# A change to a kernel

A Trainium2 kernel in Tile for eight cores. Each change is traced through the code before it is run; then its result is given, and at the end why.

## The inputs

From the reference program:

~~~python
kernel_name = 'mk_flamingo_gated_d1_seqx_r8_89dc6f'
~~~

The reference program's inputs, by name, type and shape, before any split over the cores:

~~~text
x: bfloat16 [8, 100, 256]
ctx_2048: bfloat16 [8, 1444, 256]
g_xattn: bfloat16 [1]
g_ffn: bfloat16 [1]
L0_xattn_Wq: bfloat16 [256, 2048]
L0_xattn_Wk: bfloat16 [256, 2048]
L0_xattn_Wv: bfloat16 [256, 2048]
L0_xattn_Wo: bfloat16 [2048, 256]
L0_ffn_gate_w: bfloat16 [64, 256]
L0_ffn_w_gate: bfloat16 [64, 176, 256]
L0_ffn_w_up: bfloat16 [64, 176, 256]
L0_ffn_w_down: bfloat16 [64, 256, 176]
L0_ffn_sh_gate: bfloat16 [352, 256]
L0_ffn_sh_up: bfloat16 [352, 256]
L0_ffn_sh_down: bfloat16 [256, 352]
~~~

## The kernel

This version passes the check below.

~~~python
import concourse.bass as bass
import concourse.tile as tile
from concourse import mybir
from concourse.masks import make_identity
F32 = mybir.dt.float32
BF16 = mybir.dt.bfloat16
ACT = mybir.ActivationFunctionType
ALU = mybir.AluOpType
AX = mybir.AxisListType
CORES = ("core_a", "core_b", "hbm")
S, D, NK, H, HD = 100, 256, 1444, 16, 128
E, F, EL, FS = 64, 176, 8, 352
CAP = 150
KT = 12
KLAST = NK - 11 * 128
GH = 4
GN = GH * S
FT = EL * F // 128
LO, HI = 1e-18, 1e18
SPLIT = ((0, 64), (64, 36))
def input_shard_spec():
    return {
        "x": (CORES, None, None),
        "ctx_2048": (CORES, None, None),
        "L0_ffn_w_gate": (CORES, None, None),
        "L0_ffn_w_up": (CORES, None, None),
        "L0_ffn_w_down": (CORES, None, None),
    }
def kernel(tc, ins, outs):
    nc = tc.nc
    out = outs[0]
    with (
        tc.sbuf_pool(name="big", bufs=1) as big,
        tc.sbuf_pool(name="work", bufs=2) as work,
        tc.psum_pool(name="ps_s", bufs=4) as ps_s,
        tc.psum_pool(name="ps_o", bufs=1) as ps_o,
        tc.psum_pool(name="ps_m", bufs=2) as ps_m,
    ):
        x_sb = big.tile([S, D], BF16, name="x_sb")
        ctx = big.tile([128, KT, D], BF16, name="ctx")
        ctx_d = ins["ctx_2048"][0]
        wq = [big.tile([128, 2, 512], BF16, name=f"wq{g}") for g in range(4)]
        wk = [big.tile([128, 2, 512], BF16, name=f"wk{g}") for g in range(4)]
        wv = big.tile([128, 2, H * HD], BF16, name="wv")
        wo = big.tile([128, H, D], BF16, name="wo")
        wq_d = ins["L0_xattn_Wq"][:, :].rearrange("(k p) n -> p k n", p=128)
        wk_d = ins["L0_xattn_Wk"][:, :].rearrange("(k p) n -> p k n", p=128)
        wv_d = ins["L0_xattn_Wv"][:, :].rearrange("(k p) n -> p k n", p=128)
        wo_d = ins["L0_xattn_Wo"][:, :].rearrange("(h p) n -> p h n", p=128)
        def cols(g):
            return slice(g * 512, (g + 1) * 512)
        def ctx_load(eng, a, b):
            eng.dma_start(ctx[:, a:b, :], ctx_d[a * 128 : b * 128, :].rearrange("(k p) d -> p k d", p=128))
        ones = big.tile([128, 512], BF16, name="ones")
        nc.vector.memset(ones[:], 1.0)
        nc.sync.dma_start(x_sb[:], ins["x"][0])
        nc.scalar.dma_start(wk[0][:], wk_d[:, :, cols(0)])
        nc.sync.dma_start(wq[0][:], wq_d[:, :, cols(0)])
        ctx_load(nc.scalar, 0, 4)
        ctx_load(nc.sync, 4, 8)
        ctx_load(nc.sync, 8, 11)
        nc.sync.dma_start(ctx[0:KLAST, 11, :], ctx_d[11 * 128 : NK, :])
        for g in range(1, 4):
            nc.sync.dma_start(wk[g][:], wk_d[:, :, cols(g)])
            nc.sync.dma_start(wq[g][:], wq_d[:, :, cols(g)])
            if g == 1:
                gsc = big.tile([128, 2], BF16, name="gsc")
                nc.sync.dma_start(gsc[:, 0:1], ins["g_xattn"][:].unsqueeze(0).to_broadcast([128, 1]))
                nc.sync.dma_start(gsc[:, 1:2], ins["g_ffn"][:].unsqueeze(0).to_broadcast([128, 1]))
                nc.sync.dma_start(wv[:, :, 0:1024], wv_d[:, :, 0:1024])
                nc.sync.dma_start(wo[:, 0:8, :], wo_d[:, 0:8, :])
        nc.sync.dma_start(wv[:, :, 1024:2048], wv_d[:, :, 1024:2048])
        nc.sync.dma_start(wo[:, 8:16, :], wo_d[:, 8:16, :])
        gw = big.tile([E, D], BF16, name="gw")
        nc.sync.dma_start(gw[:], ins["L0_ffn_gate_w"][:, :])
        wg = big.tile([128, FT, D], BF16, name="wg")
        wu = big.tile([128, FT, D], BF16, name="wu")
        wd = big.tile([128, 2, EL * F], BF16, name="wd")
        nc.sync.dma_start(
            wg[:], ins["L0_ffn_w_gate"][:, :, :].rearrange("e f d -> (e f) d").rearrange("(p t) d -> p t d", t=FT)
        )
        nc.sync.dma_start(
            wu[:], ins["L0_ffn_w_up"][:, :, :].rearrange("e f d -> (e f) d").rearrange("(p t) d -> p t d", t=FT)
        )
        for m in range(2):
            nc.sync.dma_start(
                wd[:, m, :].rearrange("p (e f) -> p e f", e=EL),
                ins["L0_ffn_w_down"][:, m * 128 : (m + 1) * 128, :].rearrange("e p f -> p e f"),
            )
        shg = big.tile([128, 3, D], BF16, name="shg")
        shu = big.tile([128, 3, D], BF16, name="shu")
        shd = big.tile([128, 2, FS], BF16, name="shd")
        for t, nm in ((shg, "L0_ffn_sh_gate"), (shu, "L0_ffn_sh_up")):
            nc.sync.dma_start(t[:, 0:2, :], ins[nm][0:256, :].rearrange("(k p) d -> p k d", p=128))
            nc.sync.dma_start(t[0:96, 2, :], ins[nm][256:352, :])
        nc.sync.dma_start(shd[:], ins["L0_ffn_sh_down"][:, :].rearrange("(k p) f -> p k f", p=128))
        mhalf = big.tile([S, 1], F32, name="mhalf")
        nc.gpsimd.memset(mhalf[:], -0.5)
        idf = big.tile([128, 128], F32, name="idf")
        make_identity(nc, idf[:])
        idb = big.tile([128, 128], BF16, name="idb")
        nc.vector.tensor_copy(idb[:], idf[:])
        onef = big.tile([128, 1], F32, name="onef")
        nc.vector.memset(onef[:], 1.0)
        pre = big.tile([1, 1], F32, name="pre")
        nc.scalar.activation(pre[:], onef[0:1, :], ACT.Exp)
        ctxT = big.tile([128, 2, NK], BF16, name="ctxT")
        qkT = big.tile([128, 2, H * S], BF16, name="qkT")
        wgT = big.tile([128, 2, EL * F], BF16, name="wgT")
        wuT = big.tile([128, 2, EL * F], BF16, name="wuT")
        wdT = big.tile([128, FT, D], BF16, name="wdT")
        shgT = big.tile([128, 2, FS], BF16, name="shgT")
        shuT = big.tile([128, 2, FS], BF16, name="shuT")
        shdT = big.tile([128, 3, D], BF16, name="shdT")
        gwT = big.tile([128, 2, E], F32, name="gwT")
        xT_all = big.tile([128, 8, 2 * S], BF16, name="xT_all")
        w_all = big.tile([EL, 8, S], BF16, name="w_all")
        y_all = [big.tile([128, 8, 2 * n], BF16, name=f"y_all{i}") for i, (_, n) in enumerate(SPLIT)]
        fin_all = big.tile([S, 8, D], BF16, name="fin_all")
        xT_own = big.tile([128, 2 * S], BF16, name="xT_own")
        wT_own = big.tile([E, S], BF16, name="wT_own")
        y_own = [big.tile([128, 8, 2 * n], BF16, name=f"y_own{i}") for i, (_, n) in enumerate(SPLIT)]
        fin_own = big.tile([S, D], BF16, name="fin_own")
        x1 = big.tile([S, D], F32, name="x1")
        lall = big.tile([S, H], F32, name="lall")
        rall = big.tile([S, H], F32, name="rall")
        wba = [big.tile([128, 8 * n], BF16, name=f"wba{i}") for i, (_, n) in enumerate(SPLIT)]
        wkT = [big.tile([128, GH, D], BF16, name=f"wkT{i}") for i in range(2)]
        pbuf = [big.tile([128, KT, GN], BF16, name=f"pbuf{i}") for i in range(2)]
        def layernorm(src, dst):
            st = work.tile([S, 6], F32, name="bnst")
            mv = work.tile([S, 2], F32, name="bnmv")
            rs = work.tile([S, 1], F32, name="bnrs")
            nc.vector.bn_stats(st[:], src)
            nc.vector.bn_aggr(mv[:], st[:])
            nc.vector.tensor_scalar(rs[:], mv[:, 1:2], 1e-5, None, ALU.add)
            nc.gpsimd.tensor_tensor(rs[:], rs[:], mhalf[:], ALU.pow)
            nc.vector.tensor_scalar(dst, src, mv[:, 0:1], rs[:], ALU.subtract, ALU.mult)
        def mtile(shape, dt, name):
            return ps_m.tile(shape, dt, name=name, tag="m")
        def stile(shape, dt, name):
            return ps_s.tile(shape, dt, name=name, tag="s")
        cc_cm = tc.collective(
            replica_groups=[list(range(8))],
            shared_outs=[xT_all[:], w_all[:], y_all[0][:], y_all[1][:], fin_all[:]],
            sems=6,
        )
        cpv, cps = nc.vector.tensor_copy, nc.scalar.copy
        PEONLY = {mybir.EngineType.PE}
        with cc_cm as cc:
            xn = big.tile([S, D], BF16, name="xn")
            layernorm(x_sb[:], xn[:])
            for p in pbuf:
                nc.gpsimd.memset(p[32:64, 11, :], 0.0)
                nc.gpsimd.memset(p[64:128, 11, :], 0.0)
            emat = big.tile([EL, 128], BF16, name="emat")
            nc.gpsimd.memset(emat[:], 1.0)
            nc.gpsimd.affine_select(
                out=emat[:], in_=emat[:], pattern=[[1, 128]], compare_op=ALU.is_ge, fill=0.0, base=0,
                channel_multiplier=-16,
            )
            nc.gpsimd.affine_select(
                out=emat[:], in_=emat[:], pattern=[[-1, 128]], compare_op=ALU.is_ge, fill=0.0, base=15,
                channel_multiplier=16,
            )
            one8 = big.tile([EL, 8 * S], F32, name="one8")
            nc.gpsimd.memset(one8[:], 1.0)
            tg = big.tile([128, 2], F32, name="tg")
            xnT = big.tile([128, 2, S], BF16, name="xnT")
            qT = [None] * 4
            def warm(n):
                for _ in range(n):
                    pt = stile([128, 512], F32, "pwarm")
                    nc.tensor.matmul(pt[:], ones[:, 0:128], ones[:], start=True, stop=True)
            def xn_tr():
                pt = mtile([128, 2, 128], BF16, "ptx")
                for k in range(2):
                    nc.tensor.transpose(pt[:, k, 0:S], xn[:, k * 128 : (k + 1) * 128], idb[0:S, 0:S])
                cpv(xnT[:], pt[:, :, 0:S])
            def prep_w(g, cp=cpv):
                pw = mtile([128, 8, 128], BF16, "pw")
                for j in range(GH):
                    for k in range(2):
                        nc.tensor.transpose(pw[:, j * 2 + k, :], wk[g][:, k, j * HD : (j + 1) * HD], idb[:])
                cp(wkT[g % 2][:], pw[:].rearrange("p (j k) d -> p j (k d)", k=2))
            def prep_q(g):
                pq = mtile([128, GN], F32, "pq")
                for j in range(GH):
                    for k in range(2):
                        nc.tensor.matmul(
                            pq[:, j * S : (j + 1) * S], wq[g][:, k, j * HD : (j + 1) * HD], xnT[:, k, :],
                            start=(k == 0), stop=(k == 1),
                        )
                qT[g] = work.tile([128, GN], BF16, name="qT")
                cpv(qT[g][:], pq[:])
            def prep_k(g, k, cp=cpv):
                pk = mtile([128, GN], F32, "pk")
                for j in range(GH):
                    nc.tensor.matmul(
                        pk[:, j * S : (j + 1) * S], wkT[g % 2][:, j, k * 128 : (k + 1) * 128],
                        qT[g][:, j * S : (j + 1) * S], start=True, stop=True,
                    )
                cp(qkT[:, k, g * GN : (g + 1) * GN], pk[:])
            def ctx_tr(c, cp):
                pt = stile([128, 8, 128], BF16, "ptc")
                for j in range(4):
                    kt = c * 4 + j
                    r = 128 if kt < 11 else KLAST
                    for k in range(2):
                        nc.tensor.transpose(
                            pt[:, k * 4 + j, 0:r], ctx[0:r, kt, k * 128 : (k + 1) * 128], idb[0:r, 0:r]
                        )
                n = min(NK, (c + 1) * 512) - c * 512
                cp(
                    ctxT[:, :, c * 512 : c * 512 + n],
                    pt[:].rearrange("p (k j) c -> p k (j c)", k=2)[:, :, 0:n],
                )
            def score(g, kt):
                sc = stile([128, 512], F32, "sc")
                r = 128 if kt < 11 else KLAST
                for k in range(2):
                    nc.tensor.matmul(
                        sc[0:r, 0:GN], ctxT[:, k, kt * 128 : kt * 128 + r],
                        qkT[:, k, g * GN : (g + 1) * GN], start=(k == 0), stop=(k == 1),
                    )
                nc.scalar.activation(pbuf[g % 2][0:r, kt, :], sc[0:r, 0:GN], ACT.Exp, scale=HD**-0.5)
            ots = {}
            def pv(g, kt):
                if kt == 0:
                    ots[g] = [ps_o.tile([128, 512], F32, name=f"ot{m}") for m in range(2)]
                r = 128 if kt < 11 else KLAST
                for m in range(2):
                    nc.tensor.matmul(
                        ots[g][m][:, 0:GN], ctx[0:r, kt, m * 128 : (m + 1) * 128], pbuf[g % 2][0:r, kt, :],
                        start=(kt == 0), stop=(kt == KT - 1),
                    )
            s6s, rls, oTs, uTs = {}, {}, {}, {}
            def den_sum(g):
                p = pbuf[g % 2]
                s6 = work.tile([128, 6, GN], BF16, name="s6")
                nc.vector.tensor_add(s6[:], p[:, 0:6, :], p[:, 6:12, :])
                nc.vector.tensor_add(s6[:, 0:3, :], s6[:, 0:3, :], s6[:, 3:6, :])
                s6s[g] = s6
            def den_a(g):
                s6 = s6s[g]
                hs = slice(g * GH, (g + 1) * GH)
                pl = mtile([S, GH], F32, "pl")
                for j in range(GH):
                    for i in range(3):
                        nc.tensor.matmul(
                            pl[:, j : j + 1], s6[:, i, j * S : (j + 1) * S], ones[:, 0:1],
                            start=(i == 0), stop=(i == 2),
                        )
                cpv(lall[:, hs], pl[:])
                nc.vector.reciprocal(rall[:, hs], lall[:, hs])
            def den_b(g):
                hs = slice(g * GH, (g + 1) * GH)
                dg = work.tile([S, GH, S], BF16, name="dg")
                nc.vector.tensor_mul(
                    dg[:], idb[0:S, 0:S].unsqueeze(1).to_broadcast([S, GH, S]),
                    rall[:, hs].unsqueeze(2).to_broadcast([S, GH, S]),
                )
                pr = mtile([128, GN], F32, "pr")
                nc.tensor.matmul(
                    pr[:], ones[0:S, 0:128], dg[:].rearrange("p j q -> p (j q)"), start=True, stop=True
                )
                rls[g] = work.tile([128, GN], F32, name="rl")
                cps(rls[g][:], pr[:])
            def evict_o(g):
                oTs[g] = [work.tile([128, GN], BF16, name=f"oT{m}") for m in range(2)]
                cpv(oTs[g][0][:], ots[g][0][:, 0:GN])
                cps(oTs[g][1][:], ots[g][1][:, 0:GN])
            def u_mm(g):
                pu = mtile([128, GN], F32, "pu")
                for j in range(GH):
                    h = g * GH + j
                    for m in range(2):
                        nc.tensor.matmul(
                            pu[:, j * S : (j + 1) * S], wv[:, m, h * HD : (h + 1) * HD],
                            oTs[g][m][:, j * S : (j + 1) * S], start=(m == 0), stop=(m == 1),
                        )
                uTs[g] = work.tile([128, GN], BF16, name="uT")
                nc.vector.tensor_mul(uTs[g][:], pu[:], rls[g][:])
            def px_mm(g):
                px = mtile([S, D], F32, "px")
                for j in range(GH):
                    nc.tensor.matmul(
                        px[:], uTs[g][:, j * S : (j + 1) * S], wo[:, g * GH + j, :],
                        start=(j == 0), stop=(j == GH - 1),
                    )
                nc.vector.scalar_tensor_tensor(
                    x1[:], px[:], tg[0:S, 0:1], x_sb[:] if g == 0 else x1[:], ALU.mult, ALU.add
                )
            def tr_gu(src, dst, t0, cp):
                n = min(4, FT - t0)
                pt = stile([128, 2, 4, 128], BF16, "ptw")
                for j in range(n):
                    for k in range(2):
                        nc.tensor.transpose(pt[:, k, j, :], src[:, t0 + j, k * 128 : (k + 1) * 128], idb[:])
                cp(
                    dst[:, :, t0 * 128 : (t0 + n) * 128],
                    pt[:].rearrange("p k j c -> p k (j c)")[:, :, 0 : n * 128],
                )
            def tr_d(t0, cp):
                n = min(4, FT - t0)
                pt = stile([128, 4, 2, 128], BF16, "ptd")
                for j in range(n):
                    for k in range(2):
                        nc.tensor.transpose(
                            pt[:, j, k, :], wd[:, k, :].rearrange("p (c t) -> p c t", t=FT)[:, :, t0 + j], idb[:]
                        )
                cp(wdT[:, t0 : t0 + n, :], pt[:, 0:n, :, :].rearrange("p j k d -> p j (k d)"))
            def tr_sh(src, dst, cp):
                pt = stile([128, 2, 512], BF16, "pts")
                for j in range(3):
                    r = 128 if j < 2 else 96
                    for k in range(2):
                        nc.tensor.transpose(
                            pt[:, k, j * 128 : j * 128 + r], src[0:r, j, k * 128 : (k + 1) * 128], idb[0:r, 0:r]
                        )
                cp(dst[:], pt[:, :, 0:FS])
            def tr_shd(cp):
                pt = stile([128, 3, 256], BF16, "pts2")
                for j in range(3):
                    r = 128 if j < 2 else 96
                    for k in range(2):
                        nc.tensor.transpose(
                            pt[0:r, j, k * 128 : (k + 1) * 128], shd[:, k, j * 128 : j * 128 + r], idb[:]
                        )
                cp(shdT[:, 0:2, :], pt[:, 0:2, :])
                cp(shdT[0:96, 2, :], pt[0:96, 2, :])
            def tr_gw(cp):
                pg = mtile([128, 2, E], BF16, "pg")
                for k in range(2):
                    nc.tensor.transpose(pg[:, k, :], gw[:, k * 128 : (k + 1) * 128], idb[0:E, 0:E])
                cp(gwT[:], pg[:])
            with tc.manual_schedule(engines=PEONLY):
                warm(10)
                prep_w(0, cps)
                ctx_tr(0, cps)
                xn_tr()
                prep_q(0)
                ctx_tr(1, cps)
                prep_k(0, 0)
                prep_k(0, 1)
                for kt in range(4):
                    score(0, kt)
                ctx_tr(2, cpv)
                nc.scalar.activation(tg[:], gsc[:], ACT.Tanh)
                prep_w(1)
                score(0, 4)
                score(0, 5)
                prep_q(1)
                score(0, 6)
                score(0, 7)
                score(0, 8)
                prep_k(1, 0)
                score(0, 9)
                prep_k(1, 1)
                score(0, 10)
                score(0, 11)
                for g in range(4):
                    for i in range(6):
                        if g < 3:
                            score(g + 1, 2 * i)
                            score(g + 1, 2 * i + 1)
                        if i == 0:
                            den_sum(g)
                            if g > 0:
                                u_mm(g - 1)
                        pv(g, 2 * i)
                        pv(g, 2 * i + 1)
                        if i == 0 and g < 2:
                            prep_w(g + 2)
                        if i == 1 and g > 0:
                            px_mm(g - 1)
                        if i == 2:
                            if g < 2:
                                prep_q(g + 2)
                            den_a(g)
                        if i == 3:
                            if g < 2:
                                prep_k(g + 2, 0)
                            den_b(g)
                        if i == 4 and g < 2:
                            prep_k(g + 2, 1)
                        if g == 3 and i == 3:
                            ok = work.tile([S, H], F32, name="ok")
                            cnt = work.tile([S, 1], F32, name="cnt")
                            nc.vector.tensor_scalar(ok[:], lall[:], LO, None, ALU.is_ge)
                            nc.vector.scalar_tensor_tensor(
                                ok[:], lall[:], HI, ok[:], ALU.is_le, ALU.mult, accum_out=cnt[:]
                            )
                            pc = mtile([1, 1], F32, "pc")
                            nc.tensor.matmul(pc[:], cnt[:], onef[0:S, :], start=True, stop=True)
                            flag = work.tile([1, 1], mybir.dt.int32, name="flag")
                            nc.vector.tensor_scalar(flag[:], pc[:], -1.0, float(S * H), ALU.mult, ALU.add)
                    evict_o(g)
                tr_gw(cps)
                tr_gu(wg, wgT, 0, cps)
                u_mm(3)
                tr_gu(wg, wgT, 4, cps)
                px_mm(3)
                tr_gu(wg, wgT, 8, cps)
                fv = nc.values_load(flag[:], min_val=0, max_val=S * H)
                with tc.If(fv > 0):
                    cpv(x1[:], x_sb[:])
                    with tc.For_i(0, H, 1) as h:
                        srow = work.tile([S, 3, 482], F32, name="srow", bufs=1)
                        prow = work.tile([S, NK], BF16, name="prow", bufs=1)
                        mx = work.tile([S, 4], F32, name="mx")
                        for c in range(3):
                            w = 482 if c < 2 else NK - 964
                            sc = stile([128, 512], F32, "scx")
                            for k in range(2):
                                nc.tensor.matmul(
                                    sc[0:S, 0:w], qkT[:, k, bass.ds(h * S, S)],
                                    ctxT[:, k, c * 482 : c * 482 + w], start=(k == 0), stop=(k == 1),
                                )
                            cpv(srow[:, c, 0:w], sc[0:S, 0:w])
                        sflat = srow[:].rearrange("p c n -> p (c n)")[:, 0:NK]
                        nc.vector.reduce_max(mx[:, 0:1], sflat, axis=AX.X)
                        nc.vector.tensor_scalar(mx[:, 1:2], mx[:, 0:1], -(HD**-0.5), None, ALU.mult)
                        nc.scalar.activation(
                            prow[:], sflat, ACT.Exp, scale=HD**-0.5, bias=mx[:, 1:2], accum_out=mx[:, 2:3]
                        )
                        nc.vector.reciprocal(mx[:, 3:4], mx[:, 2:3])
                        px_ = pbuf[0]
                        for k0 in range(0, KT, 6):
                            pt = stile([128, 8, 128], BF16, "ptp")
                            for kt in range(k0, k0 + 6):
                                r = 128 if kt < 11 else KLAST
                                nc.tensor.transpose(
                                    pt[0:r, kt - k0, 0:S], prow[:, kt * 128 : kt * 128 + r], idb[0:S, 0:S]
                                )
                            n = 6 if k0 == 0 else 5
                            cpv(px_[:, k0 : k0 + n, 0:S], pt[:, 0:n, 0:S])
                            if n == 5:
                                cpv(px_[0:KLAST, 11, 0:S], pt[0:KLAST, 5, 0:S])
                        oT = work.tile([128, 2, S], BF16, name="oTx", bufs=1)
                        for m in range(2):
                            po = mtile([128, S], F32, "pox")
                            for kt in range(KT):
                                r = 128 if kt < 11 else KLAST
                                nc.tensor.matmul(
                                    po[:], ctx[0:r, kt, m * 128 : (m + 1) * 128], px_[0:r, kt, 0:S],
                                    start=(kt == 0), stop=(kt == KT - 1),
                                )
                            cpv(oT[:, m, :], po[:])
                        pu = mtile([128, S], F32, "pux")
                        for m in range(2):
                            nc.tensor.matmul(
                                pu[:], wv[:, m, bass.ds(h * HD, HD)], oT[:, m, :], start=(m == 0), stop=(m == 1)
                            )
                        uT = work.tile([128, S], BF16, name="uTx", bufs=1)
                        cpv(uT[:], pu[:])
                        px = mtile([S, D], F32, "pxz")
                        nc.tensor.matmul(px[:], uT[:], wo[:, bass.ds(h, 1), :], start=True, stop=True)
                        dx = work.tile([S, D], F32, name="dxx", bufs=1)
                        nc.vector.tensor_scalar(dx[:], px[:], mx[:, 3:4], tg[0:S, 0:1], ALU.mult, ALU.mult)
                        nc.vector.tensor_add(x1[:], x1[:], dx[:])
                xn2 = big.tile([S, D], F32, name="xn2")
                layernorm(x1[:], xn2[:])
                tr_gu(wu, wuT, 0, cps)
                tr_gu(wu, wuT, 4, cps)
                xnf = big.tile([128, 2, S], F32, name="xnf")
                pt = mtile([128, 2, 128], F32, "ptx2")
                for k in range(2):
                    nc.tensor.transpose(pt[:, k, 0:S], xn2[:, k * 128 : (k + 1) * 128], idf[0:S, 0:S])
                cpv(xT_own[:].rearrange("p (k t) -> p k t", k=2), pt[:, :, 0:S])
                cpv(xnf[:], pt[:, :, 0:S])
                cc.remote_dma_broadcast_einops(
                    xT_all[:], xT_own[:], remote_sem=cc.sems[0], repeat="R p f -> S p R f"
                )
                plg = mtile([S, E], F32, "plg")
                for k in range(2):
                    nc.tensor.matmul(plg[:], xnf[:, k, :], gwT[:, k, :], start=(k == 0), stop=(k == 1))
                lg = big.tile([S, E], F32, name="lg")
                cpv(lg[:], plg[:])
                top = big.tile([S, 8], F32, name="top")
                nc.vector.max(top[:], lg[:])
                nmax = big.tile([S, 1], F32, name="nmax")
                nc.vector.tensor_scalar(nmax[:], top[:, 0:1], -1.0, None, ALU.mult)
                ex = big.tile([S, E], F32, name="ex")
                zs = big.tile([S, 1], F32, name="zs")
                nc.scalar.activation(ex[:], lg[:], ACT.Exp, bias=nmax[:], accum_out=zs[:])
                nc.vector.memset(top[:, 6:8], 3.0e38)
                rest = big.tile([S, E], F32, name="rest")
                nc.vector.match_replace(rest[:], top[:], lg[:], -3.0e38)
                msk = big.tile([S, E], F32, name="msk")
                nc.vector.tensor_tensor(msk[:], rest[:], lg[:], ALU.not_equal)
                em = big.tile([S, E], F32, name="em")
                ts = big.tile([S, 1], F32, name="ts")
                nc.vector.scalar_tensor_tensor(em[:], ex[:], 1.0, msk[:], ALU.mult, ALU.mult, accum_out=ts[:])
                den = big.tile([S, 1], F32, name="den")
                nc.vector.scalar_tensor_tensor(den[:], zs[:], 1e-20, ts[:], ALU.mult, ALU.add)
                rden = big.tile([S, 1], F32, name="rden")
                nc.vector.reciprocal(rden[:], den[:])
                wgt = big.tile([S, E], F32, name="wgt")
                nc.vector.tensor_scalar(wgt[:], em[:], rden[:], 1e-30, ALU.mult, ALU.max)
                nc.vector.tensor_mul(wgt[:], wgt[:], msk[:])
                tr_gu(wu, wuT, 8, cps)
                tr_d(0, cps)
                tr_d(4, cpv)
                tr_d(8, cpv)
                tr_sh(shg, shgT, cpv)
                tr_sh(shu, shuT, cpv)
                tr_shd(cpv)
                pwt = mtile([E, 128], F32, "pwt")
                nc.tensor.transpose(pwt[:, 0:S], wgt[:], idf[0:S, 0:S])
                cpv(wT_own[:], pwt[:, 0:S])
                cc.remote_dma_broadcast_einops(
                    w_all[:], wT_own[:], remote_sem=cc.sems[1], rearrange="R (S e) t -> S e R t"
                )
                hsh = big.tile([128, 3, S], BF16, name="hsh")
                def shared():
                    for j in range(3):
                        r = 128 if j < 2 else 96
                        pgu = mtile([128, 2, S], F32, "pgu")
                        for i, wt in enumerate((shgT, shuT)):
                            for k in range(2):
                                nc.tensor.matmul(
                                    pgu[0:r, i, :], wt[:, k, j * 128 : j * 128 + r], xT_own[:, k * S : (k + 1) * S],
                                    start=(k == 0), stop=(k == 1),
                                )
                        sg = work.tile([128, S], BF16, name="sgs")
                        nc.scalar.activation(sg[0:r, :], pgu[0:r, 0, :], ACT.Silu)
                        nc.vector.tensor_mul(hsh[0:r, j, :], pgu[0:r, 1, :], sg[0:r, :])
                cc.wait_inc(cc.sems[0], 16, acquire=[xT_all[:]])
                cc.wait_inc(cc.sems[1], 16, acquire=[w_all[:]])
                wfl = w_all[:].rearrange("e r t -> e (r t)")
                cum = big.tile([EL, 8, S], F32, name="cum")
                mk8 = big.tile([EL, 8 * S], F32, name="mk8")
                wkeep = [big.tile([EL, 8, n], BF16, name=f"wkeep{i}") for i, (_, n) in enumerate(SPLIT)]
                xv = xT_all[:].rearrange("p r (k t) -> p r k t", k=2)
                def v(ap):
                    return ap.rearrange("p (r t) -> p r t", r=8)
                h0a = [big.tile([128, FT, 8 * n], BF16, name=f"h0a{i}") for i, (_, n) in enumerate(SPLIT)]
                def gate_up(hf, ft):
                    t0, n = SPLIT[hf]
                    N = 8 * n
                    fs = slice(ft * 128, (ft + 1) * 128)
                    pg_ = stile([128, 512], F32, "pg_")
                    pu_ = stile([128, 512], F32, "pu_")
                    for dst, wt in ((pg_, wgT), (pu_, wuT)):
                        for k in range(2):
                            nc.tensor.matmul(
                                v(dst[:, 0:N]), wt[:, k, fs], xv[:, :, k, t0 : t0 + n],
                                start=(k == 0), stop=(k == 1),
                            )
                    sg = work.tile([128, 512], BF16, name="sg", bufs=3)
                    nc.scalar.activation(sg[:, 0:N], pg_[:, 0:N], ACT.Silu)
                    nc.vector.tensor_mul(h0a[hf][:, ft, :], pu_[:, 0:N], sg[:, 0:N])
                def weights_ready():
                    nc.vector.tensor_scalar(mk8[:], wfl, 0.0, None, ALU.is_gt)
                    nc.vector.tensor_tensor_scan(
                        cum[:].rearrange("e r t -> e (r t)"), one8[:], mk8[:], 0.0, ALU.mult, ALU.add
                    )
                    for hf, (t0, n) in enumerate(SPLIT):
                        nc.vector.scalar_tensor_tensor(
                            wkeep[hf][:], cum[:, :, t0 : t0 + n], float(CAP), w_all[:, :, t0 : t0 + n],
                            ALU.is_le, ALU.mult,
                        )
                        pb = mtile([128, 512], F32, "pb")
                        nc.tensor.matmul(
                            pb[:, 0 : 8 * n], emat[:], wkeep[hf][:].rearrange("e r t -> e (r t)"),
                            start=True, stop=True,
                        )
                        cps(wba[hf][:], pb[:, 0 : 8 * n])
                def down(hf):
                    t0, n = SPLIT[hf]
                    N = 8 * n
                    yps = [ps_o.tile([128, 512], F32, name=f"yps{m}", tag=f"ot{m}") for m in range(2)]
                    for ft in range(FT):
                        h1 = work.tile([128, 512], BF16, name="h1", bufs=3)
                        nc.vector.tensor_mul(h1[:, 0:N], h0a[hf][:, ft, :], wba[hf][:])
                        for m in range(2):
                            nc.tensor.matmul(
                                yps[m][:, 0:N], wdT[:, ft, m * 128 : (m + 1) * 128], h1[:, 0:N],
                                start=(ft == 0), stop=(ft == FT - 1),
                            )
                    yo = y_own[hf][:].rearrange("p r (m t) -> p r m t", m=2)
                    cpv(yo[:, :, 0, :], v(yps[0][:, 0:N]))
                    cps(yo[:, :, 1, :], v(yps[1][:, 0:N]))
                    cc.remote_dma_broadcast_einops(
                        y_all[hf][:], y_own[hf][:], remote_sem=cc.sems[2 + hf], rearrange="R p S f -> S p R f"
                    )
                accs = {}
                def acc_sh(hf):
                    t0, n = SPLIT[hf]
                    accs[hf] = mtile([S, D], F32, "acc")
                    for j in range(3):
                        r = 128 if j < 2 else 96
                        nc.tensor.matmul(
                            accs[hf][t0 : t0 + n, :], hsh[0:r, j, t0 : t0 + n], shdT[0:r, j, :],
                            start=(j == 0), stop=False,
                        )
                def acc_y(hf):
                    t0, n = SPLIT[hf]
                    acc = accs[hf]
                    cc.wait_inc(cc.sems[2 + hf], 16, acquire=[y_all[hf][:]])
                    yv = y_all[hf][:].rearrange("p r (m t) -> p r m t", m=2)
                    for r in range(8):
                        for m in range(2):
                            nc.tensor.matmul(
                                acc[t0 : t0 + n, m * 128 : (m + 1) * 128], yv[:, r, m, :], idb[:],
                                start=False, stop=(r == 7 and m == 1),
                            )
                    nc.vector.scalar_tensor_tensor(
                        fin_own[t0 : t0 + n, :], acc[t0 : t0 + n, :], tg[t0 : t0 + n, 1:2], x1[t0 : t0 + n, :],
                        ALU.mult, ALU.add,
                    )
                    cc.remote_dma_broadcast_einops(
                        fin_all[t0 : t0 + n, :, :], fin_own[t0 : t0 + n, :], remote_sem=cc.sems[4 + hf],
                        repeat="R p f -> S p R f",
                    )
                    cc.wait_inc(cc.sems[4 + hf], 16, acquire=[fin_all[t0 : t0 + n, :, :]])
                    nc.sync.dma_start(
                        out[:, t0 : t0 + n, :].rearrange("r p f -> p r f"), fin_all[t0 : t0 + n, :, :]
                    )
                for ft in range(FT):
                    gate_up(0, ft)
                    if ft == 5:
                        shared()
                weights_ready()
                down(0)
                for ft in range(FT):
                    gate_up(1, ft)
                    if ft == 4:
                        acc_sh(0)
                        acc_sh(1)
                down(1)
                acc_y(0)
                acc_y(1)
~~~

## The check

Each version is built for the chip and then run in the instruction-level simulator with its race detector on. The run must end, and the outputs must be finite and agree with the reference within bounds. A version can fail by a data race, a semaphore race, a deadlock, NaN or inf, wrong values, a read of memory that it has not written, or a refusal by the build. The simulator fills memory that was never written with NaN and refuses most reads of bytes that still belong to an earlier tile. Tile gives a tile its slot at its first write; tiles of one tag take their slots in the order in which the code first writes them, while other ready work may be reordered; a deadlock over slots is found when the kernel is built.

## Change 1, to the kernel above

~~~diff
--- before.py
+++ after.py
@@ -146,7 +146,7 @@
             sems=6,
         )
         cpv, cps = nc.vector.tensor_copy, nc.scalar.copy
-        PEONLY = {mybir.EngineType.PE}
+        ORDER = {mybir.EngineType.PE, mybir.EngineType.Activation, mybir.EngineType.DVE}
         with cc_cm as cc:
             xn = big.tile([S, D], BF16, name="xn")
             layernorm(x_sb[:], xn[:])
@@ -334,44 +334,45 @@
                 for k in range(2):
                     nc.tensor.transpose(pg[:, k, :], gw[:, k * 128 : (k + 1) * 128], idb[0:E, 0:E])
                 cp(gwT[:], pg[:])
-            with tc.manual_schedule(engines=PEONLY):
-                warm(10)
+            with tc.manual_schedule(engines=ORDER):
+                warm(6)
                 prep_w(0, cps)
-                ctx_tr(0, cps)
                 xn_tr()
                 prep_q(0)
-                ctx_tr(1, cps)
+                ctx_tr(0, cps)
                 prep_k(0, 0)
-                prep_k(0, 1)
+                prep_k(0, 1, cps)
                 for kt in range(4):
                     score(0, kt)
-                ctx_tr(2, cpv)
-                nc.scalar.activation(tg[:], gsc[:], ACT.Tanh)
+                    if kt == 1:
+                        ctx_tr(1, cpv)
                 prep_w(1)
                 score(0, 4)
                 score(0, 5)
-                prep_q(1)
+                ctx_tr(2, cpv)
                 score(0, 6)
                 score(0, 7)
+                prep_q(1)
                 score(0, 8)
+                score(0, 9)
                 prep_k(1, 0)
-                score(0, 9)
-                prep_k(1, 1)
                 score(0, 10)
                 score(0, 11)
+                prep_k(1, 1)
+                nc.scalar.activation(tg[:], gsc[:], ACT.Tanh)
                 for g in range(4):
                     for i in range(6):
                         if g < 3:
                             score(g + 1, 2 * i)
                             score(g + 1, 2 * i + 1)
-                        if i == 0:
-                            den_sum(g)
-                            if g > 0:
-                                u_mm(g - 1)
+                        if i == 0 and g > 0:
+                            u_mm(g - 1)
                         pv(g, 2 * i)
                         pv(g, 2 * i + 1)
-                        if i == 0 and g < 2:
-                            prep_w(g + 2)
+                        if i == 0:
+                            if g < 2:
+                                prep_w(g + 2)
+                            den_sum(g)
                         if i == 1 and g > 0:
                             px_mm(g - 1)
                         if i == 2:
@@ -489,6 +490,8 @@
                 nc.vector.match_replace(rest[:], top[:], lg[:], -3.0e38)
                 msk = big.tile([S, E], F32, name="msk")
                 nc.vector.tensor_tensor(msk[:], rest[:], lg[:], ALU.not_equal)
+                tr_gu(wu, wuT, 8, cps)
+                tr_d(0, cps)
                 em = big.tile([S, E], F32, name="em")
                 ts = big.tile([S, 1], F32, name="ts")
                 nc.vector.scalar_tensor_tensor(em[:], ex[:], 1.0, msk[:], ALU.mult, ALU.mult, accum_out=ts[:])
@@ -499,19 +502,14 @@
                 wgt = big.tile([S, E], F32, name="wgt")
                 nc.vector.tensor_scalar(wgt[:], em[:], rden[:], 1e-30, ALU.mult, ALU.max)
                 nc.vector.tensor_mul(wgt[:], wgt[:], msk[:])
-                tr_gu(wu, wuT, 8, cps)
-                tr_d(0, cps)
                 tr_d(4, cpv)
-                tr_d(8, cpv)
-                tr_sh(shg, shgT, cpv)
-                tr_sh(shu, shuT, cpv)
-                tr_shd(cpv)
-                pwt = mtile([E, 128], F32, "pwt")
-                nc.tensor.transpose(pwt[:, 0:S], wgt[:], idf[0:S, 0:S])
-                cpv(wT_own[:], pwt[:, 0:S])
-                cc.remote_dma_broadcast_einops(
-                    w_all[:], wT_own[:], remote_sem=cc.sems[1], rearrange="R (S e) t -> S e R t"
-                )
+                def route_send():
+                    pwt = mtile([E, 128], F32, "pwt")
+                    nc.tensor.transpose(pwt[:, 0:S], wgt[:], idf[0:S, 0:S])
+                    cpv(wT_own[:], pwt[:, 0:S])
+                    cc.remote_dma_broadcast_einops(
+                        w_all[:], wT_own[:], remote_sem=cc.sems[1], rearrange="R (S e) t -> S e R t"
+                    )
                 hsh = big.tile([128, 3, S], BF16, name="hsh")
                 def shared():
                     for j in range(3):
@@ -527,7 +525,6 @@
                         nc.scalar.activation(sg[0:r, :], pgu[0:r, 0, :], ACT.Silu)
                         nc.vector.tensor_mul(hsh[0:r, j, :], pgu[0:r, 1, :], sg[0:r, :])
                 cc.wait_inc(cc.sems[0], 16, acquire=[xT_all[:]])
-                cc.wait_inc(cc.sems[1], 16, acquire=[w_all[:]])
                 wfl = w_all[:].rearrange("e r t -> e (r t)")
                 cum = big.tile([EL, 8, S], F32, name="cum")
                 mk8 = big.tile([EL, 8 * S], F32, name="mk8")
@@ -551,16 +548,19 @@
                     sg = work.tile([128, 512], BF16, name="sg", bufs=3)
                     nc.scalar.activation(sg[:, 0:N], pg_[:, 0:N], ACT.Silu)
                     nc.vector.tensor_mul(h0a[hf][:, ft, :], pu_[:, 0:N], sg[:, 0:N])
-                def weights_ready():
-                    nc.vector.tensor_scalar(mk8[:], wfl, 0.0, None, ALU.is_gt)
+                def weights_mask():
+                    cc.wait_inc(cc.sems[1], 16, acquire=[w_all[:]])
+                    nc.gpsimd.tensor_scalar(mk8[:], wfl, 0.0, None, ALU.is_gt)
                     nc.vector.tensor_tensor_scan(
                         cum[:].rearrange("e r t -> e (r t)"), one8[:], mk8[:], 0.0, ALU.mult, ALU.add
                     )
                     for hf, (t0, n) in enumerate(SPLIT):
-                        nc.vector.scalar_tensor_tensor(
+                        nc.gpsimd.scalar_tensor_tensor(
                             wkeep[hf][:], cum[:, :, t0 : t0 + n], float(CAP), w_all[:, :, t0 : t0 + n],
                             ALU.is_le, ALU.mult,
                         )
+                def weights_spread():
+                    for hf, (t0, n) in enumerate(SPLIT):
                         pb = mtile([128, 512], F32, "pb")
                         nc.tensor.matmul(
                             pb[:, 0 : 8 * n], emat[:], wkeep[hf][:].rearrange("e r t -> e (r t)"),
@@ -620,13 +620,26 @@
                     )
                 for ft in range(FT):
                     gate_up(0, ft)
+                    if ft == 2:
+                        route_send()
+                    if ft == 3:
+                        tr_d(8, cps)
+                    if ft == 4:
+                        tr_sh(shg, shgT, cps)
                     if ft == 5:
-                        shared()
-                weights_ready()
+                        tr_sh(shu, shuT, cps)
+                    if ft == 6:
+                        weights_mask()
+                    if ft == 9:
+                        weights_spread()
                 down(0)
                 for ft in range(FT):
                     gate_up(1, ft)
-                    if ft == 4:
+                    if ft == 1:
+                        tr_shd(cps)
+                    if ft == 3:
+                        shared()
+                    if ft == 7:
                         acc_sh(0)
                         acc_sh(1)
                 down(1)
~~~

### Trace

1. The diff in order.
- `PEONLY` becomes `ORDER` = PE, Activation, DVE.
- `warm(10)` becomes `warm(6)`; the prologue is reordered: `ctx_tr(0)` after `prep_q(0)`, `ctx_tr(1, cpv)` inside the first scores, `ctx_tr(2, cpv)` after `score(0, 5)`, `prep_q(1)`/`prep_k(1, *)` later, Tanh to the end. Tags "s" and "m"; buffers `ctxT`, `qkT`, `wkT`, `tg`.
- Main loop: `den_sum(g)` moves behind `pv(g, 0)`, `pv(g, 1)` and `prep_w(g + 2)`. Buffers `pbuf`, `s6`.
- `tr_gu(wu, wuT, 8, cps)` and `tr_d(0, cps)` move up into routing; the routing transpose and send become `route_send()`.
- The wait on `cc.sems[1]` moves into `weights_mask`; two elementwise operations there go to GpSimd; the matmul part becomes `weights_spread`.
- In the expert loops `route_send`, `tr_d(8)`, `tr_sh`, `weights_mask`, `weights_spread`, `tr_shd`, `shared` and `acc_sh` get new places.

2. Extent of the manual block. `tr_gw(cps)`, the `tc.If` and both `gate_up` loops stand at the indentation of `with tc.manual_schedule`'s siblings or its body. `tr_gw(cps)` is at the `for g` level, inside the block, and `acc_y(1)` has that same indentation. So all three engines follow code order to the end. A cycle is then possible where a tile's first write needs a slot whose last reader is later in code.

3. Prologue data. Does any score read `ctxT` or `qkT` too early? `ctx_tr(0)` fills columns 0..511 before scores 0 to 3. `ctx_tr(1)` stands after score 1 and fills 512..1023 before `score(0, 4)`. `ctx_tr(2)` stands before `score(0, 6)` and fills 1024..1443: 3·128 + 36 = 420 columns, equal to `n` = 1444 − 1024. Score 8 starts at column 1024. Both halves of `qkT` group 0 come from `prep_k(0, 0)` and `prep_k(0, 1, cps)` before score 0; group 1 is finished by `prep_k(1, 1)` before the loop's first `score(1, 0)`. `xn_tr` precedes `prep_q(0)`. Every read follows its writer.

4. Slots of the prologue. Tag "s" has 4 slots; each `pwarm`, `ptc` and `sc` has its only readers inside the same call. Tag "m" has 2 and the same holds for `pw`, `ptx`, `pq`, `pk`. `qT` has 2: `qT[0]` is last read by `prep_k(0, 1)`, `qT[1]` by `prep_k(1, 1)`, both before `prep_q(2)` and `prep_q(3)`. No call holds a slot over another's need.

5. Tanh now last in the prologue: `tg` is first read in `px_mm(0)`, at g = 1, i = 1. It is written earlier in code, from `gsc` loaded by DMA.

6. Main loop. g = 0, i = 0: scores 1/0 and 1/1 write `pbuf[1]`; `pv(0, 0)` and `pv(0, 1)` read `pbuf[0]`; `prep_w(2)` overwrites `wkT[0]`, whose readers `prep_k(0, *)` are past; then `den_sum(0)` reads all of `pbuf[0]`. `den_a(0)` at i = 2 reads `s6`. g = 1: `score(2, 0)` overwrites `pbuf[0]`, after `den_sum(0)` and `pv(0, 11)` in code, so the tracked dependency points backwards. `u_mm(0)` uses `oTs[0]` from `evict_o(0)` and `rls[0]` from `den_b(0)`. g = 3: no scores; `u_mm(2)`, `den_sum(3)`, the flag at i = 3 after `den_b(3)`. The rows 36..127 of chunk 11 are zeroed by the GpSimd memsets before `den_sum`. The `ot` tiles have one slot each; `evict_o(g)` precedes `pv(g + 1, 0)`. Closed.

7. DVE and ACT order in `evict_o`, `den_b`, `u_mm`: DVE `dg` product, PE `pr`, ACT copy to `rl`, later DVE product. Every arrow goes forward in code, so three in-order queues cannot wait in a ring.

8. The `tc.If` part is a unit; its tiles and order are unchanged, and `flag` is written before `values_load`.

9. Routing. `tr_gu(wu, wuT, 8, cps)` writes columns 1024..1407 (n = 3), before any `gate_up`. `route_send` reads `wgt` from pool `big`, complete before the loop. `gate_up(0, 0..2)` precede it and need `xT_all` only, whose wait stays ahead of the loop.

10. Cross-core order. Is a core able to wait for something its peers send only after waiting on it? Each core sends `xT_own`, waits on `sems[0]`, computes, sends `wT_own` at ft = 2, then waits on `sems[1]` at ft = 6. The send of weights on a peer depends on the first exchange, which depends on no earlier `wait_inc`. The sequence 0, 1, 2, 3, 4, 5 of distinct semaphores has no cycle. Each is still raised by one broadcast per core and waited on once with 16. The engine that carries the wait is not printed; a send is always earlier in code than its wait.

11. `w_all` readers: `wfl` is only a view built earlier; the first true reads are in `weights_mask`, after its own `wait_inc(... acquire=[w_all[:]])`. The reads on GpSimd at `wfl` and `w_all[:, :, t0 : t0 + n]` are tile accesses after the acquire. No read is moved ahead of the wait.

12. GpSimd operands. `mk8` [8, 800] F32, `w_all` BF16, `cum` F32, `wkeep` BF16 are all SBUF, so the PSUM ban in the Trainium skill is not touched. Partitions 0..7 belong to Q7 core 0, so the skill's warning on consecutive Pool instructions across cores does not bite; the scan on DVE between them is a cross-engine dependency anyway. Is `scalar_tensor_tensor` with `is_le` and `mult` legal on GpSimd? The Trainium skill does not say; its arithmetic is the same, so only a build refusal remains possible.

13. `weights_spread` at ft = 9 makes two `pb` in tag "m", each read by `cps` at once; `wba[hf]` is complete before `down(0)`. `wdT` comes from `tr_d(0)`, `tr_d(4)` and `tr_d(8)` (ft = 3, 3 tiles, 8..10), all before `down(0)`.

14. Second loop: `tr_shd` at ft = 1, `shared` at ft = 3, `acc_sh` at ft = 7. `shgT`, `shuT` were written at ft = 4 and 5 of the first loop. `hsh` and `shdT` precede `acc_sh`; row ranges use `r` = 96 for the third part on both sides.

15. Tag "m" at the end: the three `pgu` are released inside `shared`, then the two `acc` tiles take both slots until `acc_y`. Does anything request "m" in between? `gate_up` uses "s", `down(1)` uses `ot0`/`ot1`, `acc_y` allocates none. So holding both slots blocks nobody; the open accumulations sit in separate banks.

16. Work tags: `sg` 3, `h1` 3, `sgs` 2, each consumed in its own call. No tile is new or larger, so space is unchanged. PSUM stays 4 + 2 + 2 = 8 banks.

17. Weighing. No race, early read, slot cycle or changed value appears. The riskiest new access is the GpSimd read of `w_all`, closed by the `cc.wait_inc(cc.sems[1], 16, acquire=[w_all[:]])` directly ahead of it. What is left is whether the build takes `scalar_tensor_tensor` on GpSimd, which stays open. The forecast is a pass.

Verdict before the run: it passes the check (chance of passing: 72 in 100).

### Result

The version was refused by the build.

~~~text
ValueError: I-1218: Engine Pool is invalid for TensorScalarPtr instruction. Must be DVE. A scalar_tensor_tensor runs only on the Vector engine (DVE), and the compiler refuses the program. Use nc.vector.scalar_tensor_tensor
~~~

## Trying a fix

Step 12 found this and left it open: the message says Engine Pool is invalid for `TensorScalarPtr` and must be DVE. It names no line, but the only `scalar_tensor_tensor` on GpSimd is the `wkeep[hf][:]` one in `weights_mask`. The repair puts that call on the Vector engine; the `mk8` `tensor_scalar` on GpSimd is another instruction and stays.

~~~diff
--- before.py
+++ after.py
@@ -556,5 +556,5 @@
                     )
                     for hf, (t0, n) in enumerate(SPLIT):
-                        nc.gpsimd.scalar_tensor_tensor(
+                        nc.vector.scalar_tensor_tensor(
                             wkeep[hf][:], cum[:, :, t0 : t0 + n], float(CAP), w_all[:, :, t0 : t0 + n],
                             ALU.is_le, ALU.mult,
~~~

The call returns to the engine that carried it before the change, with the same operands, so the named refusal goes. Its `cum` input comes from the scan directly ahead of it on the same queue, and `w_all` is acquired earlier, so no arrow turns backwards. The risk is a second fault behind the refusal: the `mk8` `tensor_scalar` with `is_gt` on GpSimd, or a wait ring among three ordered engines. Both look less likely than a pass. Chance of passing: 77 in 100.

The patched version passed the check.

The run confirms that with `wkeep` formed on `nc.vector` the build accepts the program and the check passes; it was not run on a chip. The patch cures the fault for the check and adds no ordering beyond the call's place in the DVE order. It gives up the GpSimd placement of one of the two moved operations. The `mk8` `tensor_scalar` stays on GpSimd, and no other call needs mending.

## Why change 1 failed

The rule that decides the case comes from the build's message: a `scalar_tensor_tensor` exists on the Vector engine only, so shapes, dtypes, memory space and order play no part. The call stands in a loop over the two entries of `SPLIT`, so both instructions it creates are illegal. Before the change, `weights_ready` formed `wkeep` through `nc.vector`, and that protected these lines.

On a chip. The build refuses this version, so no program exists and nothing reaches a chip.

The trace in hindsight. Step 12 met the fault without settling it. It asked whether `scalar_tensor_tensor` with `is_le` and `mult` is legal on GpSimd and kept the gap as a remaining risk; step 17 left it open and still forecast a pass. Memory space, partitions and core sharing were checked, but not whether Pool has the instruction. In the kernel before change 1, each `scalar_tensor_tensor` is on `nc.vector`, while the direct `nc.gpsimd` calls are `memset`, `affine_select` and one `tensor_tensor` line: no printed line supported the new placement, and a new engine for an instruction was the diff's most exposed point.

Step 2 holds: `tr_gw(cps)` and `acc_y(1)` stand one level deeper than `with tc.manual_schedule`, at the level of `warm(6)` and `for g in range(4):`, so the expert loops are inside the block. Step 17 named the `w_all` read as the riskiest access; its wait does close it, as the pass of the patched version bears out, with `mk8` still read from `w_all` on GpSimd. Step 10 left open which engine carries the wait: `wait_inc` by default executes nothing and delays this core's later accesses of `w_all`.

To carry over. When a change moves an instruction from `nc.vector` to `nc.gpsimd`, check that Pool has that instruction at all, apart from operand memory and partitions: `scalar_tensor_tensor` is Vector-only and has to stay on `nc.vector`, while the `tensor_scalar` beside it may move.
